# A change to a kernel

A Trainium2 kernel in raw Bass. Each change is traced through the code before it is run; then its result is given, and at the end why.

## The inputs

From the reference program:

~~~python
kernel_name = 'mk_gnn_preln_d4_gnn_r8_a6dd3f'
~~~

The reference program's inputs, by name, type and shape:

~~~text
x: float32 [6250, 64]
src: int32 [200000]
dst: int32 [200000]
edge_attr_16: float32 [200000, 16]
edge_attr_32: float32 [200000, 32]
L0_gnn_W_msg: float32 [2, 144, 128]
L0_gnn_b_msg: float32 [2, 128]
L0_gnn_W_ih: float32 [2, 192, 128]
L0_gnn_W_hh: float32 [2, 192, 64]
L0_gnn_b_ih: float32 [2, 192]
L0_gnn_b_hh: float32 [2, 192]
L1_gnn_W1: float32 [64, 128]
L1_gnn_b1: float32 [128]
L1_gnn_W2: float32 [128, 64]
L1_gnn_b2: float32 [64]
L2_gnn_W_l: float32 [64, 64]
L2_gnn_b_l: float32 [64]
L2_gnn_W_r: float32 [64, 64]
L2_gnn_W_e: float32 [16, 64]
L2_gnn_b_e: float32 [64]
L3_gnn_W1: float32 [64, 160]
L3_gnn_b1: float32 [64]
L3_gnn_W2: float32 [64, 64]
L3_gnn_b2: float32 [64]
L3_gnn_w_ih: float32 [192, 64]
L3_gnn_w_hh: float32 [192, 64]
L3_gnn_b_ih: float32 [192]
L3_gnn_b_hh: float32 [192]
~~~

## The kernel

This version passes the check below. Parts that the changes do not touch are left out, as marked.

~~~python
import concourse.bass as bass
from concourse import mybir
from contextlib import ExitStack
P = 128
N = 6250
E = 200000
H = 64
F16, F32 = 16, 32
NT = -(-N // P)
TB = 4
NB = -(-NT // TB)
NTP = NB * TB
CH = -(-E // P)
CHE = CH + 12
CHP = 13 * P
PAD_DST = 8191
GC = 6
TH = 3
GMAX = (CH + GC) * 171 >> 10
NG = -(-CH // GC)
# ... lines 21 to 23 left out
PAD_C = NG * GC
NV = NG - 1 + NT
VW = 320
VB = VW // 4 - 1
GL = NG + 3
FAR = 4096.0
SC = 6
SMAX = -(-(CH + 1) // (2 * SC))
RAW = 2 * 2 * SC
RBG = 4
RBLK = RBG * RAW
RBMAX = -(-SMAX // RBG)
EPS = 1e-5
DW = 8
WT = P // DW
NW = NT * WT
WL = 16
# ... lines 41 to 47 stand in the diff
NTQ = (NT + 3) // 4
CHB = CH + 5
DENSE = 4
ONES_F = 0x42600000
SHIFTED_F = 0x42000000
GWMAX = -(-(CH + GW) // GW)
TC = NT * P
E16W = F16 + 1
HX = H + 2 + E16W
SCALE = 8.0
BIG_BITS = 0x40404040
f32 = mybir.dt.float32
bf16 = mybir.dt.bfloat16
f16 = mybir.dt.float16
f8 = mybir.dt.float8e4
i32 = mybir.dt.int32
# ... lines 64 to 68 left out
ds = bass.ds
def gnn(nc, D, out):
    with ExitStack() as ctx:
        def sb(name, shape, dt=f32):
            return ctx.enter_context(nc.sbuf_tensor(name, shape, dt))
# ... lines 74 to 87 left out
        amat = [a.bitcast(f8).rearrange("p (s d) -> p s d", d=P) for a in amat_w]
# ... lines 89 to 93 left out
        ored = hsp_odd[:, 0:TC // 4].bitcast(i32)
# ... lines 95 to 99 left out
        x_flat = x[:, :, :].rearrange("p t f -> p (t f)")
        h = sb("h", [P, NTP, H])
        aux = h
        h_flat = h[:, :, :].rearrange("p t f -> p (t f)")
        deg = sb("deg", [P, NTP])
        mu = sb("mu", [P, NTP])
        rstd = sb("rstd", [P, NTP])
        dinv = sb("dinv", [P, NTP])
        rcnt = sb("rcnt", [P, NTP])
        has = sb("has", [P, NTP])
        src_i = sb("src_i", [P, CHP], i32)
        dst_s = sb("dst_s", [P, CHP], i16)
# ... lines 112 to 119 stand in the diff
        neg_base = sb("neg_base", [P, NTP])
        pcol_i = sb("pcol_i", [P, 1], i32)
        pcol = sb("pcol", [P, 1])
        tbase = sb("tbase", [P, NTP])
        ident = sb("ident", [P, P])
        ident_h = sb("ident_h", [P, P], bf16)
        ones_c = sb("ones_c", [P, 1])
        zrow_h = sb("zrow_h", [1, WC], bf16)
        zeros = sb("zeros", [P, RBLK])
        pwf = sb("pwf", [P, 2])
        pw = sb("pw", [P, 2], bf16)
        pw_i = sb("pw_i", [P, 4], i32)
        W = {k: sb("sb_" + k, list(a.shape)) for k, a in D.items() if k[0] == "w"}
        scr = sb("scr", [P, 3 * CHP])
        hsp = [a.bitcast(bf16).rearrange("p (t f) -> p t f", f=3 * H) for a in (scr[:, 0:NT * 3 * H // 2], hsp_odd)]
        raw = scr[:, 0:2 * CHP]
        cidx_i = scr[:, 0:CHP].bitcast(i32)
        cidx = scr[:, 2 * CHP:3 * CHP]
# ... lines 138 to 142 left out
        stat_w = sb("stat_w", [P, VW * 5 + GL])
        eparts = stat_w[:, 0:6 * SC * E16W].rearrange("p (b k j f) -> p b k j f", b=2, k=3, j=SC)
        eparts_h = stat_w[:, 0:6 * SC * E16W].bitcast(bf16).rearrange(
            "p (b k j f w) -> p b k j f w", b=2, k=3, j=SC, w=2)[:, :, :, :, :, 1]
        otile = stat_w[:, 6 * SC * E16W:6 * SC * E16W + P * SC].bitcast(bf16).rearrange("p (b d j) -> p b d j", b=2, j=SC)
        visit_tab = stat_w[0:1, 0:VW * 5].bitcast(i32).rearrange("o (b a w) -> o b a w", a=5, w=4)
        group_tab = stat_w[0:1, VW * 5:VW * 5 + GL].bitcast(i32)
        ge_visit = stat_w[:, 0:VW // 2].bitcast(bf16)
        ge_here = stat_w[:, VW // 2:VW].bitcast(bf16)
        vcol = sb("vcol", [P, 4])
        vcol_h = sb("vcol_h", [P, 2], bf16)
        itiles = sb("itiles", [P, P, SC], i16)
        rowp = scr[0:1, 0:2 * P].rearrange("o (p a) -> o p a", a=2)
        rowf = scr[0:1, 2 * P:6 * P].rearrange("o (a p) -> o a p", p=P)
        rowg = scr[0:1, 10 * P:14 * P + 8].rearrange("o (a p) -> o a p", p=P + 2)[:, :, 0:P + 1]
        rowi = scr[0:1, 6 * P:10 * P].bitcast(i32).rearrange("o (a p) -> o a p", p=P)
        cand = sb("cand", [P, TB, H])
        dif = sb("dif", [P, TB, H])
        cand_flat = cand[:, :, :].rearrange("p t f -> p (t f)")
        dif_flat = dif[:, :, :].rearrange("p t f -> p (t f)")
        bp = [2 * (TC // 4)]
        def build_part(width):
            bp[0] += width
            assert bp[0] <= CHE * E16W
            return arena[:, bp[0] - width:bp[0]]
        src_words = build_part(CHB * NTQ).bitcast(i32).rearrange("p (c k) -> p c k", k=NTQ)
# ... lines 169 to 183 stand in the diff
        dsub_f = lokey
        dsel = dst_word[:, :, 0].bitcast(i32)
        bound_words = [a[:, k * (NW // 2):(k + 1) * (NW // 2)] for a, n in ((scr, 8), (stat_w, 4), (late, 4)) for k in range(n)]
        bounds = [a.bitcast(bf16) for a in bound_words]
        edges = x_flat[:, NT * RBLK // 2:NT * RBLK // 2 + NW // 2].bitcast(f16)
        first_row = late[0:1, 0:NW]
        end_row = late[0:1, NW:2 * NW]
        rkey_i = cand_flat[:, 0:RBLK].bitcast(i32)
        rkey = cand_flat[:, RBLK:2 * RBLK]
        rsel = dif_flat[:, 0:RBLK]
        rexp = dif_flat[:, RBLK:2 * RBLK]
# ... lines 195 to 200 left out
        cidx0 = sb("cidx0", [P, RBMAX])
        last_i = sb("last_i", [P, NTP], i32)
        lp = [0]
        def late_part(width):
            lp[0] += width
            assert lp[0] <= 2 * CHP
            return late[:, lp[0] - width:lp[0]]
# ... lines 208 to 211 left out
        low_b = late_part(CHP // 2).bitcast(bf16)
        low_i = late[:, CHP // 2:CHP // 2 + CHP].bitcast(i32)
        row_g = late[0:1, CHP // 2 + CHP:CHP // 2 + CHP + VW]
        edge_used = [0]
        def edge_part(width):
            edge_used[0] += width
            assert edge_used[0] <= 3 * CHP
            return scr[:, edge_used[0] - width:edge_used[0]]
# ... lines 220 to 239 left out
        idx_st = sb("idx_st", [P, GC], i32)
# ... lines 241 to 243 left out
        hT_odd = late[0:HX, 0:TB * P]
# ... lines 245 to 260 left out
        bank_w = [ps_z[0], ps_z[1], ps_t, ps_a]
# ... lines 262 to 265 left out
        low_dram = nc.dram_tensor("low_dram", (CHP * P,), bf16).ap()
# ... lines 267 to 277 left out
        s_wsem = sem("s_wsem")
        s_keys = sem("s_keys")
        s_woh = [sem(f"s_woh{i}") for i in range(GS)]
        s_win = sem("s_win")
        s_winf = [sem(f"s_winf{i}") for i in range(GF)]
# ... lines 283 to 369 left out
        def bc(ap2, n):
            return ap2.unsqueeze(2).broadcast_to([ap2.shape[0], ap2.shape[1], n])
        def first_chunk(eng, lo, g, size=GC, last=CH + GC - 1):
            return nc.s_assert_within(eng.snap(lo + g * size), 0, last, skip_runtime_bounds_check_because=
                                      "the last group starts at or below this chunk")
        def visits(eng, block, first, last):
            lim = [(1, NG), (0, PAD_C), (0, NT - 1), (0, NT - 1), (0, PAD_C)]
# ... lines 377 to 379 left out
            vals = [nc.s_assert_within(r, *lim[first + k // 4], skip_runtime_bounds_check_because="the counts bound it")
# ... lines 381 to 386 left out
                for m, regs in enumerate(visits(eng, i, first, last)):
                    visit(None, m, *regs)
            for n0 in (NV // 4 * 4 - 4, NV // 4 * 4):
                for m, regs in enumerate(visits(eng, n0 // 4, first, last)):
                    if n0 + m < NV:
                        visit(n0 + m, m, *regs)
        def load_windows(eng, t, first):
            _, vals = nc.values_load_multi_w_load_instructions(
                win_tab[0:1, ds(t, 1), first:2, :].rearrange("o t a w -> o (t a w)"), engines=[eng.engine],
                min_val=0, max_val=CH, skip_runtime_bounds_check_because="chunk numbers and counts")
            lim = [(0, CH - 1), (0, GWMAX - 1)][first:]
            vals = [nc.s_assert_within(r, *lim[k // WT], skip_runtime_bounds_check_because="the search bounds it")
# ... lines 399 to 405 stand in the diff
                min_val=0, max_val=NT * GMAX, skip_runtime_bounds_check_because="chunk numbers and counts")
            return [nc.s_assert_within(vals[k - k0], *lim[k], skip_runtime_bounds_check_because="the search bounds it")
                    for k in which]
        consts = [k for k in D if k[0] == "w"]
        n_load = len(consts)
        dst_cm = arena[:, 0:13 * P].bitcast(i32)
        consts = [k for k in D if k[0] == "w"]
        n_load = len(consts)
        SPLIT = [(0, 13), (13, 26), (26, 39), (39, NT)]
        PT_B = 8
        PT_SPLIT = [(0, PT_B * TB), (PT_B * TB, NT)]
        block = ctx.enter_context(nc.Block())
        @block.sync
        def _(sp):
# ... lines 420 to 483 left out
            def group(g, r, landed):
                if isinstance(g, int) and not AHEAD <= g < NG - RING + AHEAD:
                    pass
                else:
                    done = sp.value_load(group_tab[0:1, ds(g - AHEAD, 1)], min_val=1, max_val=NV)
                    sp.wait_ge(s_done, done)
                    sp.sem_inc(s_free, 1)
                sp.wait_ge(s_row[r], landed)
                sp.sem_inc(s_land, 1)
            for g in range(RING):
                group(g, g, 16 * GC)
            with sp.Fori(1, NG // RING) as i:
                landed = sp.snap((i + 1) * (16 * GC))
                for r in range(RING):
                    group(i * RING + r, r, landed)
            for g in range(NG // RING * RING, NG):
                group(g, g % RING, 16 * GC * (g // RING + 1))
# ... lines 501 to 505 left out
        def _(pool):
            pool.memset(vcol_h[:, 0:1], 1.0)
            pool.iota(pcol_i[:, :], [[0, 1]], base=0, channel_multiplier=1)
            pool.iota(cidx_i, [[1, CHP]], base=1, channel_multiplier=0)
            pool.iota(rkey_i.rearrange("p (k o) -> p k o", o=2), [[P, RBLK // 2], [0, 2]], base=1,
                      channel_multiplier=0).then_inc(s_cst, 1)
            for s in (s_gtf, s_rzf, *s_rawf, *s_ohf, *s_stf, s_accf, s_df, *s_gf, *s_seg, *s_woh, *s_winf, *s_atf, *s_alf, s_qf):
# ... lines 513 to 525 left out
            pool.memset(zrow_h[:, :], 0.0)
# ... lines 527 to 533 left out
            with pool.Fori(0, NT) as t:
                lo, _, _, ng = load_range(pool, t, (0, 1, 2, 3))
                with pool.Fori(0, ng) as g:
                    c = first_chunk(pool, lo, g, 2 * SC, CH - 1)
                    for b in range(2):
                        features = e16a[:, ds(c + b * SC, SC), :]
# ... lines 540 to 553 left out
            def spread():
                pool.wait_ge(s_twd, 1)
                pool.sem_inc(s_twd, -1)
                with pool.Fori(0, NT) as t:
                    lo, ng = load_range(pool, t)
                    with pool.Fori(0, ng) as g:
                        c = first_chunk(pool, lo, g)
# ... lines 561 to 612 left out
        def _(act):
# ... lines 614 to 670 left out
            with act.Fori(0, NT) as t:
                lo, _, _, ng, nr, n0 = load_range(act, t, (0, 1, 2, 3, 4, 5))
                def columns(g, to, at):
                    c = first_chunk(act, lo, g, 2 * SC, CH - 1)
                    for b in range(2):
                        act.wait_ge(s_e1f, 1)
                        act.sem_inc(s_e1f, -1)
                        act.copy(eparts[:, b, 0, :, :], e16a[:, ds(c + b * SC, SC), :]).then_inc(s_e1, 1)
# ... lines 679 to 685 left out
                with act.If(act.snap(nr - 1)):
                    act.wait_ge(s_rawz, 1)
                    act.sem_inc(s_rawz, -1)
                    with act.Fori(RBG, ng) as g:
                        columns(g, raw, g * RAW)
                    act.drain().then_inc(s_rawc, 1)
            act.drain().then_inc(s_raw0, 1)
            for k in range(3):
                act.wait_ge(s_wc, 1)
                act.sem_inc(s_wc, -1)
                act.copy(W[f"w_i{k}"][:, :], bank_c[k][:, 256:256 + 3 * H])
                act.copy(W[f"w_h{k}"][:, :], bank_c[k][0:HX, 0:256]).then_inc(s_wcd, 1)
            act.wait_ge(s_sq, 1)
# ... lines 699 to 725 stand in the diff
                act.wait_ge(s_tp, 1)
                act.sem_inc(s_tp, -1)
                act.copy(auxT[:, b * TB * P:(b + 1) * TB * P], (ps_m, ps_acc)[b % 2][0:H, :]).then_inc(s_hT, 1)
            norm()
            split(hsp[0], h, split_rest, SCALE)
            act.wait_ge(s_low, 1)
            act.sem_inc(s_low, -1)
            act.dma_start(low_dram.rearrange("(p k) -> p k", p=P), low_b).then_inc(s_lowd, 16)
            act.wait_ge(s_lowd, 16)
            gru()
            def product(op):
                act.wait_ge(s_a, 1)
                act.sem_inc(s_a, -1)
                op().then_inc(s_aT, 1)
# ... lines 740 to 757 left out
            with act.Fori(0, NB):
                copy_uT()
                product(lambda: act.activation(aT[:, :], ps_a[:, :], ACT.Relu, bias=W["w_b1c"][:, 0:1]))
# ... lines 761 to 767 left out
            def mean_block(after):
                copy_uT()
                product(lambda: act.copy(aT[0:H, :], ps_a[0:H, :]))
# ... lines 771 to 791 left out
        def _(pe):
            def zero_acc(stop):
                return pe.matmul(ps_acc[:, 0:3 * H], zrow_h[0:1, 0:P], zrow_h[0:1, 0:3 * H], start=not stop, stop=stop)
            def spread(k):
                total = pe.value_load(tile_tab[0:1, NT:NT + 1, 2], min_val=0, max_val=NT * GMAX)
                first = pe.snap(total * k * big)
                with pe.Fori(0, NT) as t:
                    (ng,) = load_range(pe, t, (1,))
                    before = pe.value_load(tile_tab[0:1, ds(t, 1), 2:3].rearrange("o w a -> o (w a)"), min_val=0, max_val=NT * GMAX)
# ... lines 801 to 803 left out
                    def add(g):
                        landed = pe.snap((first + before + g + 1) * 16)
                        for b in range(TH):
# ... lines 807 to 812 left out
                            pe.drain().then_inc(s_gf[b], 1)
# ... lines 814 to 910 left out
            def layer(k, first=None, second=None, hh=None, pq=False):
                def turn():
                    front(True, hh is not None)
                def product(b):
                    pe.wait_ge(s_uT, 1)
                    pe.sem_inc(s_uT, -1)
                    first(b).then_inc(s_a, 1)
# ... lines 918 to 931 left out
                def block(b, late, tiles=(None, None, None)):
# ... lines 933 to 939 left out
                    else:
                        product(b)
                    if late:
# ... lines 943 to 945 left out
                    if late:
# ... lines 947 to 962 left out
                    with pe.Fori(2 if pq else 1, NB - 1) as b:
                        block(b - 1, pq, (0, 1, 2))
                        tile(k, 3)
                    tile(k, 0)
                    block(NB - 2, pq)
                    block(NB - 1, pq)
                if pq:
                    late_rows()
                    late_products()
            def build_tile(t, dense=False):
                if True:
# ... lines 974 to 993 stand in the diff
                for a in range(2):
                    for half in range(2):
                        m = pe.matmul(bank_w[2 * a + half][0:1, 0:NW // 2], vcol_h[:, 0:1],
                                      bounds[k % 8 * 2 + a][:, half * (NW // 2):(half + 1) * (NW // 2)],
                                      start=k == 0, stop=k == 12)
                m.then_inc(s_bndf, 1)
            pe.wait_ge(s_cst2, 1)
            pe.sem_inc(s_cst2, -1)
            pe.wait_ge(s_tab, 1)
            pe.sem_inc(s_tab, -1)
            pe.wait_ge(s_vt, 1)
# ... lines 1005 to 1009 left out
            def stats_tile(t, i):
                (ng,) = load_range(pe, t, (3,))
# ... lines 1012 to 1014 left out
                pe.matmul(sums, zrow_h[0:1, 0:P], zrow_h[0:1, 0:3 * E16W], start=True, stop=False)
                with pe.Fori(0, ng):
                    for b in range(2):
# ... lines 1018 to 1021 left out
                        for j in range(SC):
# ... lines 1023 to 1028 left out
                        for j in range(SC):
                            m = pe.matmul(sums, otile[:, b, :, j], eparts_h[:, b, :, j, :], start=False, stop=False)
                        m.then_inc(s_ohf[b], 1)
                pe.matmul(sums, zrow_h[0:1, 0:P], zrow_h[0:1, 0:3 * E16W], start=False, stop=True).then_inc(s_st, 1)
# ... lines 1033 to 1046 left out
            with pe.Fori(0, DENSE) as t:
                build_tile(t, True)
            with pe.Fori(DENSE, NT) as t:
# ... lines 1050 to 1064 left out
            pe.matmul(ps_d[0:1, 0, 0:VW], vcol_h[:, 0:1], ge_visit, start=True, stop=True)
            pe.matmul(ps_d[0:1, 1, 0:VW], vcol_h[:, 1:2], ge_visit, start=True, stop=True)
# ... lines 1067 to 1097 left out
        def _(v):
            def link(ins):
                ins.then_inc(s_v, 1)
                v.wait_ge(s_v, 1)
                v.sem_inc(s_v, -1)
            def block_of(buf, b):
                return buf[:, ds(b * TB, TB), :]
            def norm():
                link(v.reduce_sum(mu[:, :], x[:, :, :], AX))
                link(v.tensor_scalar(mu[:, :], mu[:, :], 1.0 / H, None, ALU.mult))
                v.tensor_tensor(pair[:, :, H:], x[:, :, :], bc(mu[:, :], H), ALU.subtract).then_inc(s_sq, 1)
# ... lines 1109 to 1111 left out
                link(v.tensor_scalar(rstd[:, :], rstd[:, :], 1.0 / H, EPS, ALU.mult, ALU.add))
# ... lines 1113 to 1118 left out
                link(v.scalar_tensor_tensor(out=h[:, :, :], in0=pair[:, :, H:], scalar=0.0,
                                            in1=bc(rstd[:, :], H), op0=ALU.max, op1=ALU.mult))
                link(v.memset(pair[:, NT:, 0:H], 0.0))
            def norm_block(b):
                xb = block_of(x, b)
                link(v.reduce_sum(mu4[:, :], xb, AX))
                link(v.tensor_scalar(mu4[:, :], mu4[:, :], 1.0 / H, None, ALU.mult))
                link(v.tensor_tensor(cand[:, :, :], xb, bc(mu4[:, :], H), ALU.subtract))
                link(v.tensor_tensor(dif[:, :, :], cand[:, :, :], cand[:, :, :], ALU.mult))
                link(v.reduce_sum(rstd4[:, :], dif[:, :, :], AX))
                link(v.tensor_scalar(rstd4[:, :], rstd4[:, :], 1.0 / H, EPS, ALU.mult, ALU.add))
# ... lines 1130 to 1132 left out
                link(v.scalar_tensor_tensor(out=block_of(h, b), in0=cand[:, :, :], scalar=0.0,
                                            in1=bc(rstd4[:, :], H), op0=ALU.max, op1=ALU.mult))
            def make_onehots(c, b):
                v.wait_ge(s_seg[b], 1)
                v.sem_inc(s_seg[b], -1)
                v.tensor_tensor(onehot[:, 2 * b:2 * b + 2, :], bc(dst_s[:, ds(c + 2 * b, 2)], P),
                                itile[:, :].unsqueeze(1).broadcast_to([P, 2, P]), ALU.is_equal).then_inc(s_oh, 1)
# ... lines 1140 to 1145 left out
            def spread():
                with v.Fori(0, NT) as t:
                    lo, ng = load_range(v, t)
                    link(v.tensor_scalar(itile[:, :], iota_h[:, 0:P], tbase[:, ds(t, 1)], None, ALU.add))
                    with v.Fori(0, ng) as g:
                        c = first_chunk(v, lo, g)
# ... lines 1152 to 1154 left out
                link(v.tensor_scalar(pair[:, 0:NT, 0:H], pair[:, 0:NT, 0:H], 1.0 / SCALE, None, ALU.mult))
            def edge_net():
                def mask(m, n2):
                    return v.tensor_tensor(masks[:, m, :, :], drel[:, n2, :].unsqueeze(1).broadcast_to([P, P, GC]),
                                           itiles[:, :, :], ALU.is_equal)
                def relative(c, t, n2):
                    return v.tensor_scalar(drel[:, n2, :], dst_s[:, ds(c, GC)], tbase[:, ds(t, 1)], None, ALU.subtract)
                def turned(m):
# ... lines 1163 to 1166 left out
                    v.tensor_scalar(onehotT[:, m, :], dst_rows[:, m, :], pcol[:, 0:1], None, ALU.is_equal).then_inc(s_ohT, 1)
# ... lines 1168 to 1175 left out
                def visit(n, m, g1, c2, t2, before):
                    def has(k):
                        return n is None or 0 <= n + k < NV
                    q = nc.s_assert_within(v.snap((g1 + (RING - 1)) % RING), 0, RING - 1,
                                           skip_runtime_bounds_check_because="the remainder of a group's number")
# ... lines 1181 to 1214 left out
                    if has(-2):
                        total(before, m).then_inc(s_v, 1)
# ... lines 1217 to 1227 left out
                for k in (NV - 2, NV - 1):
                    before = visits(v, (k + 2) // 4, 0, 4)[(k + 2) % 4][3]
                    link(summed(k))
                    link(total(before, k))
# ... lines 1232 to 1234 left out
            def to_split(b):
                v.wait_ge(s_qf, 1)
                v.sem_inc(s_qf, -1)
                v.tensor_scalar(qblk, block_of(h, b), SCALE, None, ALU.mult).then_inc(s_hb, 1)
            def candidates(g=ps_g):
                v.wait_ge(s_rz, 1)
                v.sem_inc(s_rz, -1)
                link(v.tensor_tensor(cand[:, :, :], rz[:, :, 0:H], g[:, :, 3 * H:], ALU.mult))
                v.tensor_tensor(cand[:, :, :], cand[:, :, :], g[:, :, 0:H], ALU.add).then_inc(s_cd, 1)
            def mixed(b):
# ... lines 1245 to 1247 left out
                link(v.tensor_tensor(dif[:, :, :], dif[:, :, :], rz[:, :, H:], ALU.mult))
# ... lines 1249 to 1280 left out
            def layer(staged, update, early=None, phases=True, pq=None):
# ... lines 1282 to 1294 left out
                def step(b, late):
# ... lines 1296 to 1298 left out
                    if late:
# ... lines 1300 to 1355 left out
            def split(parts, rows, rest, scale=1.0):
                v.sem_inc(s_sp1, 1)
                for t0, t1 in SPLIT:
                    v.wait_ge(s_sp2, 1)
                    v.sem_inc(s_sp2, -1)
                    v.scalar_tensor_tensor(out=rest[:, t0:t1, :], in0=rows[:, t0:t1, :], scalar=scale,
                                           in1=parts[:, t0:t1, 0:H], op0=ALU.mult, op1=ALU.subtract).then_inc(s_sp1, 1)
# ... lines 1363 to 1370 left out
            def visit_table():
                v.wait_ge(s_rows, 1)
                v.sem_inc(s_rows, -1)
                tiles, back = ps_d[0:1, 0, 0:VW], ps_d[0:1, 1, 0:VW]
# ... lines 1375 to 1378 left out
                link(v.tensor_tensor(row_g, iota_h[0:1, 0:VW], back, ALU.subtract))
                v.tensor_scalar(field(0), at(row_g, 0), 1.0, float(NG), ALU.add, ALU.min)
                v.tensor_scalar(field(1), at(row_g, 2), float(GC), float(PAD_C), ALU.mult, ALU.min)
                v.tensor_scalar(field(4), at(row_g, 4), float(GC), float(PAD_C), ALU.mult, ALU.min)
# ... lines 1383 to 1385 left out
                v.tensor_scalar(visit_tab[:, 0, 3, 0:1], row_g[:, 1:2], float(GC), None, ALU.mult)
                link(v.scalar_tensor_tensor(out=group_tab, in0=iota_h[0:1, 0:GL], scalar=1.0, in1=ps_m[0:1, 0:GL],
# ... lines 1388 to 1394 left out
            def first_sums():
# ... lines 1396 to 1398 left out
                def tile(t, b):
                    v.wait_ge(s_d, 1)
                    v.sem_inc(s_d, -1)
                    link(v.tensor_tensor(ored, ored, amat[b].rearrange("p s d -> p (s d)").bitcast(i32),
                                         ALU.bitwise_or))
                    v.sem_inc(s_alf[b], 1)
                    link(v.tensor_reduce(pair[:, ds(t, 1), 0:H],
                                         ps_z[b % 2][:, 0:3 * H].rearrange("p (k f) -> p f k", k=3), AX, ALU.add))
                    v.sem_inc(s_df, 1)
                with v.Fori(0, NT // 4) as i:
                    for b in range(4):
                        tile(i * 4 + b, b)
                tile(NT - 1, 0)
            def build_tile(t, b, dense=False):
                v.wait_ge(s_keys, 1)
                v.sem_inc(s_keys, -1)
                for i, rest, k, lo, more in load_windows(v, t, 0):
# ... lines 1416 to 1424 stand in the diff
                    group(lo, i)
                    with v.If(more):
                        with v.Fori(0, more) as g:
                            if dense:
                                for a in range(2):
                                    group(first_chunk(v, lo + (GW + a * GW), g, 2 * GW, CHB - GW), GF + a)
                            else:
                                group(first_chunk(v, lo + GW, g, GW, CHB - GW), rest)
            v.wait_ge(s_cst, 1)
            link(v.tensor_copy(cidx, cidx_i))
            v.tensor_scalar(edges, cidx[:, 0:NW], float(DW), float(-DW), ALU.mult, ALU.add)
# ... lines 1436 to 1439 left out
            link(v.tensor_scalar(mm13[:, 0, :], mm13[:, 0, :], float(1 - DW), None, ALU.add))
# ... lines 1441 to 1445 left out
            v.tensor_scalar(iota_h[:, :], cidx[:, 0:WC], -1.0, None, ALU.add)
            v.tensor_scalar(tbase[:, :], cidx[:, 0:NTP], float(P), float(-P), ALU.mult, ALU.add)
            v.tensor_scalar(neg_base[:, :], cidx[:, 0:NTP], float(-WT * P), float(WT * P), ALU.mult, ALU.add)
            v.tensor_scalar(cidx0[:, :], cidx[:, 0:RBMAX], float(P * 2 * SC * RBG), float(-P * 2 * SC * RBG),
                            ALU.mult, ALU.add)
            v.tensor_copy(pcol[:, :], pcol_i[:, :])
            v.tensor_copy(rkey, rkey_i)
            link(v.tensor_copy(itiles[:, :, :], bc(cidx[:, 0:P], SC)))
            v.tensor_scalar(itiles[:, :, :], itiles[:, :, :], float(-(P + 1)), None, ALU.add)
            v.tensor_scalar(cidx, cidx, float(P), float(-P), ALU.mult, ALU.add)
# ... lines 1456 to 1458 left out
            link(v.tensor_scalar(lohi[:, 5:6], pcol[:, :], float(P // 2 - 1), None, ALU.add))
            link(v.tensor_copy(pw_i[:, 3:4], lohi[:, 5:6]))
            link(v.tensor_scalar(pw_i[:, 1:2], pw_i[:, 3:4], 23, None, ALU.logical_shift_left))
            link(v.tensor_tensor(pwf[:, 1:2], pw_i[:, 1:2].bitcast(f32), lohi[:, 4:5], ALU.mult))
# ... lines 1463 to 1467 left out
            for half in range(2):
                cols = slice(half * (NW // 2), (half + 1) * (NW // 2))
                v.tensor_scalar(first_row[:, cols], bank_w[half][0:1, 0:NW // 2], float(CH - 1), None, ALU.min)
                v.tensor_copy(end_row[:, cols], bank_w[2 + half][0:1, 0:NW // 2])
            link(v.memset(rowp[:, :, :], 0.0))
            v.tensor_copy(rowp[:, 0:NT, 0], first_row.rearrange("o (t w) -> o t w", w=WT)[:, :, 0])
            link(v.tensor_copy(rowp[:, 0:NT, 1], end_row.rearrange("o (t w) -> o t w", w=WT)[:, :, WT - 1]))
            link(v.tensor_tensor(rowf[:, 2, :], rowp[:, :, 1], rowp[:, :, 0], ALU.subtract))
            link(v.tensor_scalar(rowf[:, 2, :], rowf[:, 2, :], 1.0, None, ALU.max))
            link(v.tensor_scalar(rowf[:, 3, :], rowf[:, 2, :], float(2 * SC - 1), None, ALU.add))
            link(v.tensor_scalar(rowf[:, 3, :], rowf[:, 3, :], float(-(-(1 << 16) // (2 * SC))), None, ALU.mult))
            link(v.tensor_copy(rowi[:, 2, :], rowf[:, 3, :]))
            link(v.tensor_scalar(rowi[:, 0, :], rowi[:, 2, :], 16, None, ALU.arith_shift_right))
            link(v.tensor_copy(rowf[:, 0, :], rowi[:, 0, :]))
            link(v.tensor_scalar(rowf[:, 2, :], rowf[:, 2, :], float(GC - 1), None, ALU.add))
            link(v.tensor_scalar(rowf[:, 2, :], rowf[:, 2, :], 171.0, None, ALU.mult))
            link(v.tensor_copy(rowi[:, 2, :], rowf[:, 2, :]))
            link(v.tensor_scalar(rowi[:, 1, :], rowi[:, 2, :], 10, None, ALU.arith_shift_right))
            link(v.tensor_copy(rowf[:, 2, :], rowi[:, 1, :]))
            link(v.tensor_scalar(rowf[:, 3, :], rowf[:, 0, :], float(RBG - 1), None, ALU.add))
            link(v.tensor_copy(rowi[:, 2, :], rowf[:, 3, :]))
            link(v.tensor_scalar(rowi[:, 3, :], rowi[:, 2, :], 2, None, ALU.arith_shift_right))
            link(v.memset(rowf[:, 1, :], 0.0))
            link(v.tensor_tensor_scan(rowf[:, 3, :], rowf[:, 2, :], rowf[:, 1, :], 0.0, ALU.add, ALU.add))
            link(v.memset(tile_tab[:, :, :], 0))
            v.memset(last_f[:, :], 0.0)
            v.tensor_scalar(tile_tab[:, 0:NT, 5], rowf[:, 0, 0:NT], float(RBG), None, ALU.min)
            v.tensor_copy(tile_tab[:, 0:NT, 3], rowi[:, 0, 0:NT])
            v.tensor_copy(tile_tab[:, 0:NT, 0], rowp[:, 0:NT, 0])
# ... lines 1497 to 1502 stand in the diff
            def sixths(to, of):
                link(v.tensor_scalar(rowf[:, 2, :], of, float(-(-(1 << 14) // GC)), None, ALU.mult))
                link(v.tensor_copy(rowi[:, 2, :], rowf[:, 2, :]))
                link(v.tensor_scalar(rowi[:, 3, :], rowi[:, 2, :], 14, None, ALU.arith_shift_right))
                link(v.tensor_copy(to, rowi[:, 3, :]))
            here, last, ahead = rowg[:, 1, 0:P], rowg[:, 3, 1:], rowg[:, 3, 0:P]
            sixths(here, rowp[:, :, 0])
            link(v.tensor_scalar(rowf[:, 3, :], rowp[:, :, 1], 1.0, -1.0, ALU.max, ALU.add))
            v.memset(rowg[:, 3, 0:1], -1.0)
            v.memset(rowf[:, 1, :], 1.0)
            sixths(last, rowf[:, 3, :])
            link(v.tensor_tensor(last, last, here, ALU.max))
            v.tensor_tensor(rowg[:, 2, 0:P], ahead, here, ALU.subtract)
            link(v.tensor_tensor(rowf[:, 2, :], last, here, ALU.subtract))
            link(v.tensor_tensor_scan(rowf[:, 3, :], rowf[:, 2, :], rowf[:, 1, :], 0.0, ALU.add, ALU.add))
            link(v.scalar_tensor_tensor(out=rowg[:, 0, 0:P], in0=rowf[:, 3, :], scalar=-1.0, in1=rowf[:, 2, :],
                                        op0=ALU.add, op1=ALU.subtract))
            link(v.tensor_scalar(rowg[:, 2, 0:NT], rowg[:, 2, 0:NT], 1.0, None, ALU.add))
            v.memset(rowg[:, 2, NT:P], 0.0)
            link(v.memset(rowg[:, 0, NT:P], FAR))
# ... lines 1523 to 1529 stand in the diff
                v.sem_inc(s_st, -1)
                v.tensor_reduce(aux[:, ds(t, 1), 0:E16W], ps_d[:, i, 0:3 * E16W].rearrange("p (k f) -> p f k", k=3),
                                AX, ALU.add).then_inc(s_stf[i], 1)
                v.tensor_copy(base[:, ds(t, 1)], cidx[:, ds(lo, 1)])
                with v.If(v.snap(nr - 1)):
                    v.wait_ge(s_rawc, 1)
                    v.sem_inc(s_rawc, -1)
                    link(v.memset(rmax[:, 0:1], 0.0))
                    with v.Fori(1, nr) as r:
                        link(v.tensor_scalar(rkey_i, raw[:, ds(r * RBLK, RBLK)].bitcast(i32), 23, None,
                                             ALU.logical_shift_right))
# ... lines 1541 to 1543 left out
                        link(v.scalar_tensor_tensor(out=rsel, in0=rexp, scalar=1.0,
                                                    in1=rsel, op0=ALU.is_ge, op1=ALU.mult))
                        link(v.reduce_max(rmax[:, 1:2], rsel, AX))
                        link(v.tensor_tensor(rmax[:, 0:1], rmax[:, 0:1], rmax[:, 1:2], ALU.max))
                    link(v.tensor_scalar(last_f[:, ds(t, 1)], rmax[:, 0:1], cidx[:, ds(lo, 1)], None, ALU.add))
            def stats_tile(t, before_it):
                lo, _, _, ng, nr = load_range(v, t, (0, 1, 2, 3, 4))
                link(v.tensor_scalar(itiles[:, :, :], itiles[:, :, :], float(P), None, ALU.add))
                def group(g):
                    c = first_chunk(v, lo, g, 2 * SC, CH - 1)
                    for b in range(2):
                        v.wait_ge(s_ohf[b], 1)
                        v.sem_inc(s_ohf[b], -1)
                        v.sem_inc(s_e3f, 1)
                        v.sem_inc(s_e1f, 1)
                        v.tensor_tensor(otile[:, b, :, :], dst_s[:, ds(c + b * SC, SC)].unsqueeze(1).broadcast_to([P, P, SC]),
                                        itiles[:, :, :], ALU.is_equal).then_inc(s_oh, 1)
                group(0)
# ... lines 1562 to 1566 left out
                with v.If(v.snap(ng - 1)):
                    with v.Fori(1, ng) as g:
                        group(g)
# ... lines 1570 to 1579 left out
            v.tensor_scalar(itiles[:, :, :], itiles[:, :, :], float(-P * (NT - 1)), None, ALU.add)
            link(v.tensor_copy(vcol[:, 0:3], ps_acc[:, 0:3]))
            v.tensor_copy(vcol_h[:, 1:2], vcol[:, 2:3])
            v.tensor_scalar(ge_visit, iota_h[:, 0:VW], vcol[:, 0:1], None, ALU.is_ge)
            v.tensor_scalar(ge_here, iota_h[:, 0:VW], vcol[:, 1:2], None, ALU.is_ge).then_inc(s_ge, 1)
            link(v.tensor_copy(rall[0], raw0.rearrange("p (t k) -> p t k", k=RBLK)))
            link(v.tensor_scalar(rall[1].bitcast(i32), rall[0].bitcast(i32), 23, None, ALU.logical_shift_right))
            link(v.tensor_copy(rall[0], rall[1].bitcast(i32)))
            link(v.tensor_tensor(rall[1], rall[0], rkey.unsqueeze(1).broadcast_to([P, NT, RBLK]), ALU.add))
            link(v.scalar_tensor_tensor(out=rall[1], in0=rall[0], scalar=1.0, in1=rall[1], op0=ALU.is_ge, op1=ALU.mult))
# ... lines 1590 to 1592 left out
            link(v.tensor_scalar(last_f[:, :], last_f[:, :], float(-(P // 2)), None, ALU.add))
            link(v.tensor_copy(deg[:, :], aux[:, :, F16]))
# ... lines 1595 to 1602 left out
            link(v.tensor_tensor(last_f[:, :], last_f[:, :], has[:, :], ALU.mult))
            link(v.tensor_scalar(last_f[:, :], last_f[:, :], 0.0, float(E - 1), ALU.max, ALU.min))
            link(v.tensor_copy(last_i[:, :], last_f[:, :]))
            v.sem_inc(s_last, 1)
            v.tensor_scalar(dsub, dst_i, 3, 26, ALU.bitwise_and, ALU.logical_shift_left)
            link(v.tensor_scalar(dsel, dst_i[:, 0:CHB], 2, 1, ALU.logical_shift_right, ALU.bitwise_and))
            link(v.tensor_scalar(dsub, dsub, ONES_F, None, ALU.bitwise_or))
            link(v.tensor_tensor(dst_word[:, :, 1], dsub_f[:, 0:CHB], dsel, ALU.mult))
            v.tensor_scalar(srch, src_i[:, :], P - 1, None, ALU.bitwise_and)
            link(v.tensor_tensor(dst_word[:, :, 0], dsub_f[:, 0:CHB], dst_word[:, :, 1], ALU.subtract))
            link(v.tensor_scalar(dsub, dst_i, 3, None, ALU.logical_shift_right))
            link(v.tensor_scalar(lokey, dsub, float(P), None, ALU.mult))
            link(v.tensor_tensor(lokey, lokey, srch, ALU.add))
            link(v.tensor_scalar(src_byte.bitcast(i32), src_i[:, 0:CHB], 7, 3, ALU.logical_shift_right, ALU.bitwise_and))
            v.tensor_scalar(srch, src_i[:, :], 9, None, ALU.logical_shift_right)
            link(v.tensor_scalar(src_byte.bitcast(i32), src_byte.bitcast(i32), 26, None, ALU.logical_shift_left))
# ... lines 1619 to 1633 stand in the diff
                build_tile(i * 2 + 1, 1, True)
            with v.Fori(DENSE // 2, NT // 2) as i:
                build_tile(i * 2, 0)
                build_tile(i * 2 + 1, 1)
            build_tile(NT - 1, 0)
            v.wait_ge(s_lgd, 1)
            v.sem_inc(s_lgd, -1)
            link(v.tensor_tensor(aux[:, 0:NT, 32:32 + F16], last_rows, bc(has[:, 0:NT], F16), ALU.mult))
            link(v.tensor_copy(aux[:, :, 48:49], has[:, :].unsqueeze(2)))
            v.memset(aux[:, :, 49:50], 1.0).then_inc(s_stg, 1)
            v.wait_ge(s_x, 16)
            norm()
# ... lines 1646 to 1659 left out
            link(v.tensor_tensor(pair[:, :, H:], h[:, :, :], bc(deg[:, :], H), ALU.mult))
            gru(0)
            def gru_staged(b):
                link(v.tensor_tensor(stage[:, :, H:], block_of(h, b), bc(deg[:, ds(b * TB, TB)], H), ALU.mult))
                put_rows(b)
            def gru_update(b):
# ... lines 1666 to 1668 left out
                link(v.tensor_tensor(block_of(h, b), block_of(h, b), bc(dinv[:, ds(b * TB, TB)], H), ALU.mult))
                to_split(b)
            layer(gru_staged, gru_update, early=candidates)
            def conv_sum(b):
                link(v.tensor_tensor(stage[:, :, 0:H], stage[:, :, 0:H], block_of(h, b), ALU.add))
                return v.tensor_tensor(stage[:, :, 0:H], stage[:, :, 0:H], bc(dinv[:, ds(b * TB, TB)], H), ALU.mult)
            def conv_staged(b):
                conv_sum(b).then_inc(s_stg, 1)
            def scaled(b):
                v.wait_ge(s_gt, 1)
                v.sem_inc(s_gt, -1)
                link(v.tensor_tensor(block_of(h, b), ps_g[:, :, 0:H], bc(dinv[:, ds(b * TB, TB)], H), ALU.mult))
# ... lines 1681 to 1683 left out
            def conv_out(b):
                link(conv_sum(b))
                link(v.tensor_tensor(block_of(x, b), block_of(x, b), stage[:, :, 0:H], ALU.add))
                link(v.tensor_tensor(block_of(x, b), block_of(x, b),
                                     W["w_b2r"][:, :].unsqueeze(1).broadcast_to([P, TB, H]), ALU.add))
# ... lines 1689 to 1691 left out
            def mean_staged(b):
                link(v.tensor_copy(stage[:, :, H:], block_of(h, b)))
                v.tensor_tensor(stage[:, :, 0:H], stage[:, :, 0:H], bc(rcnt[:, ds(b * TB, TB)], H),
                                ALU.mult).then_inc(s_stg, 1)
# ... lines 1696 to 1715 left out
def kernel(**inputs):
# ... lines 1717 to 1719 left out
    I = {k: np.asarray(a) for k, a in inputs.items()}
    def edges(a, pad):
        full = np.full((CHP * P,) + a.shape[1:], pad, a.dtype)
# ... lines 1723 to 1733 left out
    e16p[:, :, :F16] = edges(I["edge_attr_16"], 0).reshape(CHP, P, F16)[:CHE]
    A = {
        "x_nm": xp.reshape(NTP, P, H).transpose(1, 0, 2).reshape(P, NTP * H),
        "srcT": src.reshape(CHP, P).T, "dstT": dst.reshape(CHP, P).T, "dst_lin": dst,
        "e16": I["edge_attr_16"],
        "e16p": e16p.transpose(1, 0, 2).reshape(P, CHE * E16W),
        "e32g": edges(I["edge_attr_32"], 0).reshape(CHP, P, F32)[:PAD_C + GC].reshape(
# ... lines 1741 to 1755 left out
    A["w_b2r"] = np.broadcast_to(I["L1_gnn_b2"], (P, H))
# ... lines 1757 to 1773 left out
~~~

## The check

Each version is built for the chip and then run in the instruction-level simulator with its race detector on. The run must end, and the outputs must be finite and agree with the reference within bounds. A version can fail by a data race, a semaphore race, a deadlock, NaN or inf, wrong values, a read of memory that it has not written, or a refusal by the build. The simulator fills memory that was never written with NaN and refuses most reads of bytes that still belong to an earlier tile. The race detector takes semaphore waits and drains, with what follows from them, as order. Queue order serves between TensorE's matmuls and transposes, except in the row-tile case below; on another engine it does not order a compute instruction's write after an earlier compute instruction's read, whatever the distance. It also counts as data races, when nothing orders them, two engines on one PSUM bank and 32-partition quadrant, reads included; two matmuls from different row tiles of one tiling mode into one bank and quadrant; and two Pool instructions in which different Q7 cores both read or both write the same 16 partitions, the cores being counted from each operand's start partition. A wait on an engine's compute instruction covers its earlier compute instructions. Most reads of SBUF or PSUM bytes last written under another tensor's name are refused, padding included.

## Change 1, to the kernel above

~~~diff
--- before.py
+++ after.py
@@ -41,7 +41,7 @@
 WK = 7
 WP = NW // WK
 WC = NT * DW
-GW = 2
+GW = 3
 GF = 4
 GS = GF + 2
 WARM = 16
@@ -112,8 +112,8 @@
         late = sb("late", [P, 2 * CHP])
         lokey = x_flat[:, CHP:2 * CHP]
         dst_i = late[:, CHP:2 * CHP].bitcast(i32)
-        key_pairs = late[:, :].bitcast(f16).rearrange("p (c j) -> p c j", j=GW)
-        tile_tab = sb("tile_tab", [1, NT + 1, 7], i32)
+        keys = late[:, :].bitcast(f16).rearrange("p (c a) -> p c a", a=2)
+        tile_tab = sb("tile_tab", [1, NT + 1, 8], i32)
         win_tab = x_flat[0:1, 0:2 * NW].bitcast(i32).rearrange("o (t a w) -> o t a w", a=2, w=WT)
         flag = sb("flag", [1, 4], i32)
         iota_h = sb("iota_h", [P, WC], f16)
@@ -169,15 +169,16 @@
         src_hot = src_words.rearrange("p c k -> p (c k)").bitcast(u8).rearrange("p (c s) -> p c s", s=4 * NTQ)[:, :, 0:NT]
         src_byte = late[:, CHP:CHP + CHB]
         dst_word = build_part(CHB * 2).rearrange("p (c k) -> p c k", k=2)
-        hi_words = stat_w[:, VW:VW + GS * GW * WC // 4]
-        oh_hi_i = hi_words.bitcast(i32).rearrange("p (u j s k) -> p u j s k", u=GS, j=GW, k=2)
-        oh_hi = hi_words.bitcast(f8).rearrange("p (u j c) -> p u j c", u=GS, j=GW)
-        lo_end = NT * F16 + 2 * NW + WT * P * GW // 2
-        lo_words = [cand_flat[:, 0:P], cand_flat[:, P:2 * P], dif_flat[:, 0:P], dif_flat[:, P:2 * P],
-                    scr[:, lo_end:lo_end + P], scr[:, lo_end + P:lo_end + 2 * P]]
-        oh_lo = [a.bitcast(bf16).rearrange("p (s j) -> p s j", j=GW) for a in lo_words]
-        iota_w = scr[:, NT * F16 + 2 * NW:NT * F16 + 2 * NW + WT * P * GW // 2].bitcast(f16).rearrange(
-            "p (w s j) -> p w s j", w=WT, j=GW)
+        iota_at = NT * F16 + 2 * NW
+        lo_at = iota_at + WT * P // 2
+        hi_at = lo_at + GS * GW * P // 2
+        HI = GW * WC // 4
+        iota_w = scr[:, iota_at:lo_at].bitcast(f16).rearrange("p (w s a) -> p w s a", w=WT, a=2)
+        oh_lo = [scr[:, lo_at + u * GW * P // 2:lo_at + (u + 1) * GW * P // 2].bitcast(bf16).rearrange(
+            "p (j s) -> p j s", j=GW) for u in range(GS)]
+        hi_words = [stat_w[:, VW + u * HI:VW + (u + 1) * HI] for u in range(GS - 1)] + [scr[:, hi_at:hi_at + HI]]
+        oh_hi_i = [a.bitcast(i32).rearrange("p (j s k) -> p j s k", j=GW, k=2) for a in hi_words]
+        oh_hi = [a.bitcast(f8).rearrange("p (j c) -> p j c", j=GW) for a in hi_words]
         last_rows = scr[:, 0:NT * F16].rearrange("p (t f) -> p t f", f=F16)
         srch = x_flat[:, 0:CHP].bitcast(i32)
         dsub = lokey.bitcast(i32)
@@ -399,7 +400,7 @@
                     for k, r in enumerate(vals)]
             return [(k % GF, GF + k % 2, k, *vals[k::WT]) for k in range(WT)]
         def load_range(eng, t, which=(0, 1)):
-            lim = [(0, CH - 1), (1, GMAX), (0, NT * GMAX), (1, SMAX), (1, RBMAX), (1, RBG), (0, CH - 1)]
+            lim = [(0, CH - 1), (1, GMAX), (0, NT * GMAX), (1, SMAX), (1, RBMAX), (1, RBG), (0, CH - 1), (1, RBMAX)]
             k0, k1 = which[0], which[-1] + 1
             _, vals = nc.values_load_multi_w_load_instructions(
                 tile_tab[0:1, ds(t, 1), k0:k1].rearrange("o w a -> o (w a)"), engines=[eng.engine],
@@ -699,27 +700,36 @@
             act.sem_inc(s_sq, -1)
             act.activation(dinv[:, :], dinv[:, :], ACT.Sqrt).then_inc(s_sqd, 1)
             act.preload_act_table(ACT.Copy)
-            def tile_keys(t, b):
-                act.activation(key_pairs[:, b * CHP:(b + 1) * CHP, 0], lokey, ACT.Identity, bias=neg_base[:, ds(t, 1)])
-                act.activation(key_pairs[:, b * CHP:(b + 1) * CHP - 1, 1], lokey[:, 1:], ACT.Identity,
-                               bias=neg_base[:, ds(t, 1)]).then_inc(s_keys, 1)
+            def all_keys(t, b):
+                return act.activation(keys[:, b * CHP:(b + 1) * CHP, :], bc(lokey, 2), ACT.Identity,
+                                      bias=neg_base[:, t:t + 1])
+            def tile_keys(before, b):
+                lo, n = load_range(act, before, (6, 7))
+                with act.Fori(0, n) as g:
+                    c = first_chunk(act, lo, g, RBG * 2 * SC, CH - 1)
+                    act.activation(keys[:, ds(c + b * CHP, RBG * 2 * SC), :], bc(lokey[:, ds(c, RBG * 2 * SC)], 2),
+                                   ACT.Identity, bias=neg_base[:, ds(before + 1, 1)])
+                act.drain().then_inc(s_keys, 1)
             def build_tile(b):
                 act.wait_ge(s_atf[b], 1)
                 act.sem_inc(s_atf[b], -1)
                 for w in range(WT):
                     act.wait_ge(s_win, 1)
                     act.sem_inc(s_win, -1)
+                    act.sem_inc(s_woh[w % GF], 1)
                     act.activation(amat[b][:, :, w * DW:(w + 1) * DW],
                                    bank_w[w % GF][:, 0:WC].rearrange("p (s d) -> p s d", d=DW), ACT.Copy,
                                    scale=1.0 / SCALE, saturate=False).then_inc(s_winf[w % GF], 1)
                 act.drain().then_inc(s_at[b], 1)
             act.wait_ge(s_build, 1)
             act.sem_inc(s_build, -1)
-            tile_keys(0, 0)
+            all_keys(0, 0).then_inc(s_keys, 1)
+            all_keys(1, 1)
+            act.drain()
             with act.Fori(0, NT // 2) as i:
-                tile_keys(i * 2 + 1, 1)
+                tile_keys(i * 2, 1)
                 build_tile(0)
-                tile_keys(i * 2 + 2, 0)
+                tile_keys(i * 2 + 1, 0)
                 build_tile(1)
             build_tile(0)
             for b in range(NB):
@@ -974,20 +984,23 @@
                     for i, rest, _, more in load_windows(pe, t, 1):
                         pe.wait_ge(s_winf[i], 1)
                         pe.sem_inc(s_winf[i], -1)
-                        def group(u):
-                            pe.wait_ge(s_wsem, 1)
-                            pe.sem_inc(s_wsem, -1)
-                            for j in range(GW):
-                                m = pe.matmul(bank_w[i][:, 0:WC], oh_lo[u][:, :, j], oh_hi[:, u, j, :],
-                                              start=u < GF and j == 0, stop=False)
-                            m.then_inc(s_woh[u], 1)
-                        group(i)
+                        def product(u, j, **flags):
+                            return pe.matmul(bank_w[i][:, 0:WC], oh_lo[u][:, j, :], oh_hi[u][:, j, :],
+                                             **{"start": False, "stop": False, **flags})
+                        pe.wait_ge(s_wsem, 1)
+                        pe.sem_inc(s_wsem, -1)
+                        product(i, 0, start=True)
+                        for j in range(1, GW - 1):
+                            product(i, j)
                         with pe.If(more):
                             with pe.Fori(0, more):
                                 for u in (GF, GF + 1) if dense else (rest,):
-                                    group(u)
-                        pe.matmul(bank_w[i][:, 0:1], zrow_h[0:1, 0:P], zrow_h[:, 0:1], start=False,
-                                  stop=True).then_inc(s_win, 1)
+                                    pe.wait_ge(s_wsem, 1)
+                                    pe.sem_inc(s_wsem, -1)
+                                    for j in range(GW):
+                                        m = product(u, j)
+                                    m.then_inc(s_woh[u], 1)
+                        product(i, GW - 1, stop=True).then_inc(s_win, 1)
             pe.wait_ge(s_cst, 1)
             for k in range(13):
                 pe.wait_ge(s_bnd, k + 1)
@@ -1416,9 +1429,11 @@
                     def group(c, u):
                         v.wait_ge(s_woh[u], 1)
                         v.sem_inc(s_woh[u], -1)
-                        v.tensor_tensor(oh_lo[u], iota_w[:, k, :, :],
-                                        key_pairs[:, ds(c + b * CHP, 1), :].broadcast_to([P, P, GW]), ALU.is_equal)
-                        v.tensor_tensor(oh_hi_i[:, u, :, :, :],
+                        v.tensor_tensor(oh_lo[u].rearrange("p j (s a) -> p j s a", a=2),
+                                        iota_w[:, k, :, :].unsqueeze(1).broadcast_to([P, GW, P // 2, 2]),
+                                        keys[:, ds(c + b * CHP, GW), :].unsqueeze(2).broadcast_to([P, GW, P // 2, 2]),
+                                        ALU.is_equal)
+                        v.tensor_tensor(oh_hi_i[u],
                                         src_hot[:, ds(c, GW), :].unsqueeze(3).broadcast_to([P, GW, NT, 2]),
                                         dst_word[:, ds(c, GW), :].unsqueeze(2).broadcast_to([P, GW, NT, 2]),
                                         ALU.mult).then_inc(s_wsem, 1)
@@ -1497,6 +1512,7 @@
             v.tensor_copy(tile_tab[:, 0:NT, 1], rowi[:, 1, 0:NT])
             v.tensor_copy(tile_tab[:, 1:NT + 1, 2], rowf[:, 3, 0:NT])
             v.tensor_copy(tile_tab[:, 0:NT - 1, 6], rowp[:, 1:NT, 0])
+            v.tensor_copy(tile_tab[:, 0:NT - 1, 7], rowi[:, 3, 1:NT])
             link(v.tensor_copy(tile_tab[:, 0:NT, 4], rowi[:, 3, 0:NT]))
             v.wait_ge(s_zero, 1)
             v.sem_inc(s_tab, 3)
@@ -1523,7 +1539,9 @@
             v.sem_inc(s_vt, 1)
             link(v.tensor_tensor(end_row, end_row, first_row, ALU.subtract))
             link(v.tensor_scalar(end_row, end_row, 1.0, -1.0, ALU.max, ALU.add))
-            link(v.tensor_scalar(end_row[:, 0:DENSE * WT], end_row[:, 0:DENSE * WT], 2.0, None, ALU.add))
+            link(v.tensor_scalar(end_row[:, 0:DENSE * WT], end_row[:, 0:DENSE * WT], 3.0, float(-(-(1 << 14) // 6)),
+                                 ALU.add, ALU.mult))
+            link(v.tensor_scalar(end_row[:, DENSE * WT:], end_row[:, DENSE * WT:], float(-(-(1 << 14) // 3)), None, ALU.mult))
             def stats_end(t, i):
                 lo, _, _, _, nr = load_range(v, t, (0, 1, 2, 3, 4))
                 v.wait_ge(s_st, 1)
@@ -1619,15 +1637,14 @@
             link(v.tensor_scalar(src_byte.bitcast(i32), src_byte.bitcast(i32), SHIFTED_F, None, ALU.bitwise_or))
             link(v.tensor_scalar(src_byte, src_byte, 1.0 / 32, None, ALU.mult))
             for w in range(WT):
-                v.tensor_scalar(iota_w[:, w, :, :], bc(iota_h[:, 0:P], GW), float(w * P), None, ALU.add)
+                v.tensor_scalar(iota_w[:, w, :, :].rearrange("p s a -> p (s a)"), iota_h[:, 0:P], float(w * P), None, ALU.add)
             for k in range(NTQ):
                 last = v.scalar_tensor_tensor(out=src_words[:, :, k], in0=srch[:, 0:CHB], scalar=float(k), in1=src_byte,
                                               op0=ALU.is_equal, op1=ALU.mult)
             link(last)
             v.tensor_copy(win_tab[:, :, 0, :], first_row.rearrange("o (t w) -> o t w", w=WT))
             link(v.tensor_copy(win_tab[:, :, 1, :], end_row.rearrange("o (t w) -> o t w", w=WT)))
-            v.tensor_scalar(win_tab[:, 0:DENSE, 1, :], win_tab[:, 0:DENSE, 1, :], 2, None, ALU.arith_shift_right)
-            link(v.tensor_scalar(win_tab[:, DENSE:, 1, :], win_tab[:, DENSE:, 1, :], 1, None, ALU.arith_shift_right))
+            link(v.tensor_scalar(win_tab[:, :, 1, :], win_tab[:, :, 1, :], 14, None, ALU.arith_shift_right))
             v.sem_inc(s_build, 2)
             with v.Fori(0, DENSE // 2) as i:
                 build_tile(i * 2, 0, True)
~~~

### Trace

1. The diff in its order.
 - `GW` 2→3; `GS` stays 6, and `GWMAX` follows.
 - `key_pairs` becomes `keys` over `late`. `tile_tab` widens from 7 to 8 fields.
 - `iota_w`, `oh_lo` and `oh_hi` are laid out anew in `scr` and `stat_w`.
 - `load_range` gains a limit for field 7.
 - ACT gains `all_keys`, a range-limited `tile_keys`, and `sem_inc(s_woh[w % GF])`.
 - PE holds back product `GW - 1` of slot `i` as the stop matmul; the zero matmul is gone.
 - The V group writes three chunks. Field 7 is written, and window counts use multiply and shift 14.

2. Sizes. NT=49, WC=392, CH=1563, CHP=1664, CHB=1568, NG=261. `iota_at`=784+1568=2352, `lo_at`=2352+1024=3376, `hi_at`=3376+6·192=4528, HI=294. The end is 4822, under scr's 4992. The five `stat_w` slots run from 320 to 1790, under 1600+264=1864. Shapes: 192 words are 384 bf16 = 3·128; 294 words are 1176 f8 = 3·392 and 294 i32 = 3·49·2; `iota_w` is 2048 f16 = 16·64·2. Only `tile_tab` grows, by 200 bytes.

3. Does `stat_w` slot 4, words 1496 to 1790, destroy `group_tab` at 1600 on partition 0? `visit_table` waits on `s_rows`. Its inputs are the PE matmuls on `ps_d` with `ge_visit` and on `ps_m` with `ge_here`, which stand after both PE build loops, so the table is written after the build. `ge_visit` and `ge_here` sit below word 320 and survive. Eparts, otile and the bounds were used before the build.

4. Who else owns scr 3376 to 4822? `cidx` starts at 3328; V's reads precede many `link` waits before the build. `raw` ends at 3328 and the bounds at 3136. `last_rows` is 0 to 784, disjoint. `hsp[0]` is written by ACT after the last `s_win`, which follows every PE read. Some uses of `edge_part` are left out; the printed ones show no writer during the build.

5. Is the new one-hot operand legal and correctly ordered? Output is [P,3,64,2]; keys have free dims [3 step 2][64 step 0][2 step 1], three dims, the form the existing `oh_hi_i` operation already takes. Position 2s+a of `iota_w` holds w·128+2s+a, because it is filled from `iota_h[:, 0:P]` flattened. Both key copies are equal. Values up to 2047 are exact in f16, and a key of 2048 or more cannot round down to 2047.

6. Counts. `end_row` is max(n,1)-1. Sparse: (n-1)·5462>>14: n=1,3→0, n=4→1, n=7→2. For n-1=3k+2 the product is 16386k+10924, below 16384(k+1) while k<2730; k is at most 520. Dense: (n+2)·2731>>14: n=3→0, n=4→1, n=9→1, n=10→2. For 6k+5 the product is 16386k+13655, safe likewise. Products stay below 2^24. These equal ceil((n-3)/3) and ceil((n-3)/6). The dense overshoot is at most 5 chunks: 1563+5=1568=CHB, last start 1565=CHB-GW. The sparse count is at most 520 against the limit 521.

7. Key refresh range. `tile_keys(before, b)` loads fields 6 and 7 of row `before`: first chunk and 48-chunk block count of tile before+1. Field 7 copies `rowi[:, 3, 1:NT]`, the block count that field 4 also takes, after the linked memset and before the link and `s_tab`. The count is ceil(ceil(rows/12)/4), at most 33=RBMAX. The last start is below lo+rows, so at most 1562; 1562+48=1610 fits 1664, and in buffer 1 3274 fits 3328.

8. Can a stale key match? Tile 2 uses buffer 0, where chunks outside its range keep tile 0's bias. V reads forward only, beyond the tile's last chunk by up to 5. Those chunks hold destinations of later tiles, so lokey is at least 2048·(t+1), and with an older, smaller bias the key is at least 6144. Padding is 130944 less at most 98304. None reaches 0 to 2047. Chunks straddling the tile's end lie inside the row count and are refreshed.

9. Trips of `s_keys`. ACT gives 1 for `all_keys(0,0)`, then two per trip over 24 trips: 49. V takes one per tile: 49. i=0 writes tile 1 again into buffer 1 after a drain, then tile 2 into buffer 0. i=23 writes tiles 47 and 48. The final drain inside `tile_keys` publishes each range.

10. Is a rewrite of `keys` ordered after V's reads? Tile 2i+2 goes to buffer 0 after `build_tile(0)`, where ACT has waited 16 times on `s_win` for tile 2i. Each window's `s_win` comes after PE has taken every `s_wsem` of that window, and V's increments cover its reads. Buffer 1 follows the same chain. ACT's writes two tiles apart have drains between them.

11. `s_woh` for slots 0 to 3. Pool starts each at 1. V takes it in window w; PE's last product increments `s_win`; ACT waits and adds 1 to `s_woh[w % 4]`; V reuses the slot in w+4. PE runs matmuls in issue order, and the Trainium skill on TensorE states that they complete in order, so the last product covers products 0 and 1 too. V's decrement precedes ACT's increment through `s_wsem` and `s_win`. Slots 4 and 5 are returned by PE per group, the dense case alternating both in V and PE alike. Each semaphore ends at 1.

12. Can holding slot `i` deadlock? While it holds slot `i` in window w, PE waits only for rest groups, which V issues after slot i of w. V needs slots 4 or 5, returned within that loop by PE. V's w+4 needs ACT's window w, already fully fed. Keys for tile t+1 are issued by ACT before `build_tile(t)`, so V and ACT do not wait on each other.

13. PSUM group. Product 0 has start over columns 0 to 391 and all 128 partitions; product 1 and rest groups accumulate; product 2 has stop over the same columns. The Trainium skill on PSUM says that the first start clears the bank's bits and later matmuls add where the bits are set, which fits. The bank is guarded by `s_winf[i]` as printed, and ACT frees the one-hot slot, not the bank, before its copy.

14. `late` at the first `all_keys`: `first_row`, `end_row`, `dst_i` and `src_byte` are last read before the links that precede `s_build`. `win_tab` is shifted in one linked operation before the same increment. The x load's own wait is left out; the last read of `lokey` stands at the same point of ACT's stream.

15. No fault was found. The riskiest new access is V's overwrite of first-group slots after PE's held-back product, closed by `s_win` into `act.sem_inc(s_woh[w % GF], 1)`. Partially stale keys come next, closed by the range arithmetic. The remaining doubt is in left-out users of scr above word 4656. The forecast is a pass.

Verdict before the run: it passes the check (chance of passing: 83 in 100).

### Result

The version passed the check. It also gave the right result on a Trainium2 chip.

## Why change 1 passed

A near version failed with a data race:

~~~text
RaceCondition: Single-core race (core 0)
WRITE(late) without proper synchronization with prior op WRITE(late) which is Activation instruction #629, but this WRITE is only synchronized with Activation instructions through #627.
Prior Instruction I-7139 : ACT Activation out=[dt.float16@late_set+3328:[[6656, 128], [1, 3328]]] in=[dt.float32@x_set+1664:[[3328, 128], [1, 1664], [0, 2]], dt.float32@neg_base_set+1:[[52, 128], [1, 1]], 1, 0] func=ActivationFunctionType.Identity 
[cut]
~~~

From that version to this one:

~~~diff
--- before.py
+++ after.py
@@ -726,4 +726,5 @@
             all_keys(0, 0).then_inc(s_keys, 1)
             all_keys(1, 1)
+            act.drain()
             with act.Fori(0, NT // 2) as i:
                 tile_keys(i * 2, 1)
~~~

The easiest place to break is the start of ACT's build. `all_keys(1, 1)` fills all of buffer 1 of `keys` with tile 1's bias, and gives no increment. The first trip's `tile_keys(0, 1)` then writes tile 1's chunks into the same buffer (`c + b * CHP`, b = 1). Both are Activation instructions, and neither a semaphore nor work on another engine lies between them. Only the bare `act.drain()` after `all_keys(1, 1)` orders them.

The near version lacks exactly that line. Its message names the prior write: output `late_set+3328`, 3328 float16 elements, bias `neg_base_set+1`. Buffer 1 starts at 1664·2 = 3328, so this is `all_keys(1, 1)`. The later write is cut from the message. It is likely the `tile_keys(0, 1)` activation, "only synchronized with Activation instructions through #627" while the prior write is #629.

The deciding rule comes from the message: queue order on ACT does not order two writes to the same bytes, and a wait or drain must. In later trips the drain inside `tile_keys` orders ACT's own writes. The 16 `s_win` waits in `build_tile` cover V's reads before a buffer is rewritten. The values written twice are the same, and no chip run without the drain is shown, so harm on a chip is not established.

The trace in hindsight. The forecast was right. Step 9 decided it: "i=0 writes tile 1 again into buffer 1 after a drain" is the pair in the near version's message. Step 10 closes the later trips. Step 15 ranked the `s_woh` return and the stale keys as riskier, yet the fault one deleted line brings is this write pair.

The recount agrees: `hi_at` 4528, end 4822 under 4992, counts up to 520 against 521, 49 `s_keys` on each side.

Step 11's "Pool starts each at 1" rests on a left-out loop body, and step 4's view of `edge_part` on left-out owners. The simulator pass settles step 15's doubt about `scr` above word 4656 for the simulator, and the stale keys for the check's inputs; the chip run separately gave the right result.

To carry over. When a prologue fills a buffer that the first loop trip partly rewrites from the same non-TensorE engine, look for a wait or drain between the two writes. A drain inside the loop's helper that comes after the first rewrite does not cover it.
